# Reordering the setup before and after the row-count loop: one-hot selector prefetch, segment-mask matmuls and the `same` mask

A Trainium2 kernel in raw Bass, reviewed for correctness before it was run.

## The reference

~~~python
import numpy as np
import jax
import jax.numpy as jnp
def _softmax(x, axis=-1):
    return jax.nn.softmax(x, axis=axis)
def _gelu(x):
    return jax.nn.gelu(x, approximate=True)
def _silu(x):
    return jax.nn.silu(x)
def _sigmoid(x):
    return jax.nn.sigmoid(x)
def _layernorm(x, axis=-1, eps=1e-05):
    m = jnp.mean(x, axis=axis, keepdims=True)
    v = jnp.var(x, axis=axis, keepdims=True)
    return (x - m) / jnp.sqrt(v + eps)
def _scatter_add(tgt, idx, src, axis=0):
    return tgt.at[idx].add(src)
def _segment_sum(src, seg, n):
    return jax.ops.segment_sum(src, seg, n)
kernel_name = 'mk_gnn_resnorm_d2_gnn_r8_a79f28'
def setup_inputs(seed: int=0):
    np.random.seed(seed)
    _w = jnp.asarray
    def _rec_inputs():
        import jax
        import jax.numpy as jnp
        _gk = jax.random.key(seed)
        x = -0.000202 + 1 * jax.random.normal(jax.random.fold_in(_gk, 1), (12500, 64), jnp.float32)
        src = jax.random.randint(jax.random.fold_in(_gk, 2), (200000,), 0, 12500, jnp.int32)
        dst = jnp.minimum((12500 * jax.random.uniform(jax.random.fold_in(_gk, 3), (200000,)) ** 2.0).astype(jnp.int32), 99999)
        _o = jnp.argsort(dst, stable=True)
        src = src[_o]
        dst = dst[_o]
        edge_attr_16 = 0.000196303 + 1.00016 * jax.random.normal(jax.random.fold_in(_gk, 12), (200000, 16), jnp.float32)
        edge_attr_32 = -9.77346e-05 + 0.999888 * jax.random.normal(jax.random.fold_in(_gk, 13), (200000, 32), jnp.float32)
        return (x, src, dst, edge_attr_16, edge_attr_32)
    x, src, dst, edge_attr_16, edge_attr_32 = _rec_inputs()
    def _L0_gnn_setup():
        import jax, jax.numpy as jnp
        import numpy as np
        N, E = (12500, 200000)
        IN_DIM, OUT_DIM, EDGE_DIM, H = (64, 64, 16, 4)
        HD = OUT_DIM // H
        NEG_SLOPE = 0.2
        EPS_SOFTMAX = 1e-08
        EPS_LN = 1e-05
        key = jax.random.key(seed)
        ks = jax.random.split(key, 8)
        return {'x': jax.random.normal(ks[0], (N, IN_DIM), jnp.float32), 'edge_index': jax.random.randint(ks[1], (2, E), 0, N, jnp.int64 if jax.config.jax_enable_x64 else jnp.int32), 'edge_attr': jax.random.normal(ks[2], (E, EDGE_DIM), jnp.float32), 'W_node': jax.random.normal(ks[3], (IN_DIM, OUT_DIM), jnp.float32) / np.sqrt(IN_DIM), 'W_edge': jax.random.normal(ks[4], (EDGE_DIM, H), jnp.float32) / np.sqrt(EDGE_DIM), 'attn_src': jax.random.normal(ks[5], (H, HD), jnp.float32), 'attn_dst': jax.random.normal(ks[6], (H, HD), jnp.float32), 'ln_gamma': jnp.ones((OUT_DIM,), jnp.float32), 'ln_beta': jnp.zeros((OUT_DIM,), jnp.float32)}
    _L0_gnn_all = _L0_gnn_setup()
    _L0_gnn_in = {k: v for k, v in _L0_gnn_all.items() if k in ('W_node', 'W_edge', 'attn_src', 'attn_dst', 'ln_gamma', 'ln_beta')}
    del _L0_gnn_all
    def _L1_gnn_setup():
        import jax, jax.numpy as jnp
        import numpy as np
        N_NODES = 12500
        N_EDGES = 200000
        NODE_F = 64
        EDGE_F = 32
        OUT_F = 64
        HIDDEN = 2 * OUT_F
        IN_F = 2 * NODE_F + EDGE_F
        key = jax.random.key(seed)
        ks = jax.random.split(key, 8)
        nodes = jax.random.normal(ks[0], (N_NODES, NODE_F), dtype=jnp.float32)
        edges = jax.random.normal(ks[1], (N_EDGES, EDGE_F), dtype=jnp.float32)
        senders = jax.random.randint(ks[2], (N_EDGES,), 0, N_NODES, dtype=jnp.int32)
        receivers = jax.random.randint(ks[3], (N_EDGES,), 0, N_NODES, dtype=jnp.int32)
        W1 = jax.random.normal(ks[4], (IN_F, HIDDEN), dtype=jnp.float32) / np.sqrt(IN_F)
        b1 = jnp.zeros((HIDDEN,), dtype=jnp.float32)
        W2 = jax.random.normal(ks[5], (HIDDEN, OUT_F), dtype=jnp.float32) / np.sqrt(HIDDEN)
        b2 = jnp.zeros((OUT_F,), dtype=jnp.float32)
        Wn = jax.random.normal(ks[6], (NODE_F, OUT_F), dtype=jnp.float32) / np.sqrt(NODE_F)
        bn = jnp.zeros((OUT_F,), dtype=jnp.float32)
        return {'nodes': nodes, 'edges': edges, 'senders': senders, 'receivers': receivers, 'W1': W1, 'b1': b1, 'W2': W2, 'b2': b2, 'Wn': Wn, 'bn': bn}
    _L1_gnn_all = _L1_gnn_setup()
    _L1_gnn_in = {k: v for k, v in _L1_gnn_all.items() if k in ('W1', 'b1', 'W2', 'b2', 'Wn', 'bn')}
    del _L1_gnn_all
    return {'x': x, 'src': src, 'dst': dst, 'edge_attr_16': edge_attr_16, 'edge_attr_32': edge_attr_32, 'L0_gnn_W_node': _L0_gnn_in['W_node'], 'L0_gnn_W_edge': _L0_gnn_in['W_edge'], 'L0_gnn_attn_src': _L0_gnn_in['attn_src'], 'L0_gnn_attn_dst': _L0_gnn_in['attn_dst'], 'L0_gnn_ln_gamma': _L0_gnn_in['ln_gamma'], 'L0_gnn_ln_beta': _L0_gnn_in['ln_beta'], 'L1_gnn_W1': _L1_gnn_in['W1'], 'L1_gnn_b1': _L1_gnn_in['b1'], 'L1_gnn_W2': _L1_gnn_in['W2'], 'L1_gnn_b2': _L1_gnn_in['b2'], 'L1_gnn_Wn': _L1_gnn_in['Wn'], 'L1_gnn_bn': _L1_gnn_in['bn']}
def reference(x, src, dst, edge_attr_16, edge_attr_32, L0_gnn_W_node, L0_gnn_W_edge, L0_gnn_attn_src, L0_gnn_attn_dst, L0_gnn_ln_gamma, L0_gnn_ln_beta, L1_gnn_W1, L1_gnn_b1, L1_gnn_W2, L1_gnn_b2, L1_gnn_Wn, L1_gnn_bn):
    import jax
    import jax.numpy as jnp
    def _L0_gnn_ref(x, edge_index, edge_attr, W_node, W_edge, attn_src, attn_dst, ln_gamma, ln_beta):
        import jax, jax.numpy as jnp
        import numpy as np
        N, E = (12500, 200000)
        IN_DIM, OUT_DIM, EDGE_DIM, H = (64, 64, 16, 4)
        HD = OUT_DIM // H
        NEG_SLOPE = 0.2
        EPS_SOFTMAX = 1e-08
        EPS_LN = 1e-05
        n = x.shape[0]
        src, dst = (edge_index[0], edge_index[1])
        h = (x @ W_node).reshape(n, H, HD)
        a_src_node = jnp.einsum('nhd,hd->nh', h, attn_src)
        a_dst_node = jnp.einsum('nhd,hd->nh', h, attn_dst)
        e_score = edge_attr @ W_edge
        attn = a_src_node[src] + a_dst_node[dst] + e_score
        attn = jnp.where(attn >= 0, attn, NEG_SLOPE * attn)
        attn_max = jnp.zeros((n, H), attn.dtype).at[dst].max(attn)
        attn = jnp.exp(attn - attn_max[dst])
        attn_sum = jnp.zeros((n, H), attn.dtype).at[dst].add(attn)
        attn = attn / (attn_sum[dst] + EPS_SOFTMAX)
        msg = h[src] * attn[:, :, None]
        out = jnp.zeros((n, H, HD), h.dtype).at[dst].add(msg).reshape(n, OUT_DIM)
        y = out + h.reshape(n, OUT_DIM)
        mu = jnp.mean(y, axis=-1, keepdims=True)
        var = jnp.mean((y - mu) ** 2, axis=-1, keepdims=True)
        return (y - mu) * jax.lax.rsqrt(var + EPS_LN) * ln_gamma + ln_beta
    def _L1_gnn_ref(nodes, edges, senders, receivers, W1, b1, W2, b2, Wn, bn):
        import jax, jax.numpy as jnp
        import numpy as np
        N_NODES = 12500
        N_EDGES = 200000
        NODE_F = 64
        EDGE_F = 32
        OUT_F = 64
        HIDDEN = 2 * OUT_F
        IN_F = 2 * NODE_F + EDGE_F
        n_nodes = nodes.shape[0]
        sender_features = nodes[senders]
        receiver_features = nodes[receivers]
        concat = jnp.concatenate([sender_features, receiver_features, edges], axis=-1)
        h = jax.nn.relu(concat @ W1 + b1)
        messages = h @ W2 + b2
        aggregated = jax.ops.segment_sum(messages, receivers, num_segments=n_nodes)
        degree = jax.ops.segment_sum(jnp.ones((receivers.shape[0],), dtype=messages.dtype), receivers, num_segments=n_nodes)
        aggregated = aggregated / jnp.maximum(degree, 1.0)[:, None]
        new_nodes = aggregated + (nodes @ Wn + bn)
        return new_nodes
    edge_index = jnp.stack([src, dst])
    x = _layernorm(x + _L0_gnn_ref(x, edge_index, edge_attr_16, L0_gnn_W_node, L0_gnn_W_edge, L0_gnn_attn_src, L0_gnn_attn_dst, L0_gnn_ln_gamma, L0_gnn_ln_beta), axis=-1)
    x = _layernorm(x + _L1_gnn_ref(x, edge_attr_32, src, dst, L1_gnn_W1, L1_gnn_b1, L1_gnn_W2, L1_gnn_b2, L1_gnn_Wn, L1_gnn_bn), axis=-1)
    return x
_drawn_inputs = setup_inputs
def setup_inputs(seed=0):
    import zlib
    import numpy as np
    out = dict(_drawn_inputs(seed))
    spreads = {'L0_gnn_ln_gamma': (1.0, 0.2),
     'L0_gnn_ln_beta': (0.0, 0.1),
     'L1_gnn_b1': (0.0, 0.1),
     'L1_gnn_b2': (0.0, 0.1),
     'L1_gnn_bn': (0.0, 0.1)}
    factors = {}
    for name, (base, spread) in spreads.items():
        noise = np.random.default_rng([zlib.crc32(name.encode()), seed]).standard_normal(out[name].shape)
        drawn = base * np.exp(spread * noise) if base else spread * noise
        out[name] = jnp.asarray(drawn.astype(out[name].dtype))
    for name, factor in factors.items():
        out[name] = (out[name] * factor).astype(out[name].dtype)
    return out
~~~

## The kernel before

This version passed the check below.

Parts that the change does not touch are left out, as marked.

~~~python
from contextlib import ExitStack
import concourse.bass as bass
from concourse import mybir
F32 = mybir.dt.float32
BF16 = mybir.dt.bfloat16
I32 = mybir.dt.int32
ALU = mybir.AluOpType
ACT = mybir.ActivationFunctionType
AX = mybir.AxisListType
P = 128
N, E = 12500, 200000
D, H, HD = 64, 4, 16
F16, F32E = 16, 32
HID = 128
RECV = HID + D
SLOPE, EPS_SOFTMAX, EPS_LN = 0.2, 1e-8, 1e-5
LANE = 1568
NE = P * LANE
NB = 100
NP = P * NB
NC = 10
QUADS = [(0, 4), (4, 8), (8, NC)]
NPC = NC // 2
NK = NB // NC
REAL_Q = N // NB
ROW = D + 2 * H
ZCOL, MCOL = D, D + H
# ... lines 28 to 34 left out
BANK = 512
LOW = BANK - 1
HIGH = LANE - LOW
G1E = P // F32E
WEIGHT_DMAS_0, WEIGHT_DMAS_1 = 3, 9
XPARTS = 5
TABS = 4
ZERO_COLS = 2048
NOWHERE = 1 << 20
def build(nc, x, xT2, src, dst, e16g, e32g, W_node2, W_nodeT2, attn2, W_edge_bd, W1e_bd, W1n, gamma, beta,
          b1, W2, b2, bn, out):
    table0 = nc.dram_tensor("table0", (NP, ROW), F32).ap()
    dst_term = nc.dram_tensor("dst_term", (NE, H), F32).ap()
    rows0 = nc.dram_tensor("rows0", (NE, ROW), F32).ap()
    table1s = nc.dram_tensor("table1s", (NP, HID), F32).ap()
    table1d = nc.dram_tensor("table1d", (NP, HID), F32).ap()
    recv_term = nc.dram_tensor("recv_term", (NE, HID), F32).ap()
    rows1 = nc.dram_tensor("rows1", (NE, HID), F32).ap()
# ... lines 53 to 62 left out
    with ExitStack() as ctx:
        ctx.enter_context(nc.allow_non_contiguous_dma(reason="one column of the small tables: a few elements"))
        def sb(name, shape, dt=F32):
            return ctx.enter_context(nc.sbuf_tensor(name, shape, dt))
        def sem(name):
            return ctx.enter_context(nc.semaphore(name))
        ps = ctx.enter_context(nc.psum_tensor("ps", [P, 8, 512], F32))
# ... lines 70 to 139 left out
        LW = LANE + 2
# ... lines 141 to 177 left out
        PAIRS = NB // 2
# ... lines 179 to 230 left out
        TABG = [min(3, PAIRS - 3 * g) for g in range((PAIRS + 2) // 3)]
        COLS = [(c, min(BANK, LANE + 1 - c)) for c in range(0, LANE + 1, BANK)]
        @block.sync
        def _(sp):
            for a, b in ((wnT2[:, :], W_nodeT2), (acat[:, :], attn2), (w0[:, :], W_node2)):
                sp.dma_start(a, b).then_inc(weights_in, 16)
            for i in range(XPARTS):
                w = NB // 2 * P // XPARTS
                sp.dma_start(node_wide[:, i * w:i * w + w], xT2[:, i * w:i * w + w]).then_inc(xT_in[i], 16)
            sp.dma_start(dst_i, dst).then_inc(dst_in, 16)
            sp.wait_ge(cleared, 1)
            sp.dma_start(ends_i[0:P - 1, 1:2], dst[1:P, 0:1]).then_inc(nexts_in, 16)
# ... lines 243 to 338 left out
        def _(pool):
# ... lines 340 to 342 left out
            pool.memset(upto[:, 0:1], 0.0)
            pool.memset(ones[:, :], 1.0)
            pool.memset(ident[:, :], 0.0)
            pool.memset(eps[:, :], EPS_LN).then_inc(cleared, 1)
            pool.wait_ge(cleared, 2)
            pool.affine_select(out=ident[:, :], in_=ident[:, :], compare_op=ALU.not_equal, fill=1.0, base=0,
                               pattern=[[-1, P]], channel_multiplier=1)
            pool.affine_select(out=earlier[:, :], in_=ones[:, :], compare_op=ALU.is_gt, fill=0.0, base=0,
                               pattern=[[-1, P]], channel_multiplier=1)
            pool.iota(iota_q[:, :, :], pattern=[[1, NC], [NB, P]], base=0, channel_multiplier=0,
                      allow_small_or_imprecise_dtypes=True)
            pool.iota(node_id[:, :], pattern=[[1, NB]], base=0, channel_multiplier=NB, allow_small_or_imprecise_dtypes=True)
# ... lines 355 to 363 left out
            def gather0(slot):
                for u in range(C0):
                    pool.indirect_dma_start(G0[slot][:, u, :], None, table0,
                                            bass.IndirectOffsetOnAxis(ap=ix[slot][:, u:u + 1], axis=0)).then_inc(gathered0[slot], 16)
            for r in range(TABS):
                pool.wait_ge(tab_st[r], 16 * len(range(r, len(TABG), TABS)))
            pool.wait_ge(ends_ready, 1)
            pool.indirect_dma_start(lane_rows[:, :], None, table0,
                                    bass.IndirectOffsetOnAxis(ap=ends_i[:, 0:1], axis=0)).then_inc(lane_terms_in, 16)
            def gather_columns(lo, hi):
                for t in range(lo, hi):
                    slot, u = divmod(t, C0)
                    if u == 0:
                        pool.wait_ge(ix0_ready, slot + 1)
                    pool.indirect_dma_start(G0[slot][:, u, :], None, table0,
                                            bass.IndirectOffsetOnAxis(ap=ix[slot][:, u:u + 1], axis=0)).then_inc(gathered0[slot], 16)
            def scatter_terms(lo, hi):
                for b in range(lo, hi):
                    pool.indirect_dma_start(dst_term, bass.IndirectOffsetOnAxis(ap=start_idx[:, b:b + 1], axis=0),
                                            a_dst[:, b, :], None, bounds_check=NE - 1, oob_is_err=False).then_inc(terms_scattered, 16)
            gather_columns(0, C0)
            pool.wait_ge(terms_zeroed, 64)
# ... lines 386 to 405 left out
            def gather_last(r, rows, RG, done):
                for b in range(NC):
                    pool.indirect_dma_start(RG[r][:, b, :], None, rows,
                                            bass.IndirectOffsetOnAxis(ap=end_ix[r][:, b:b + 1], axis=0)).then_inc(done[r], 16)
            def scatter_first(r):
                for b in range(NC):
                    pool.indirect_dma_start(recv_term, bass.IndirectOffsetOnAxis(ap=start_ix[r][:, b:b + 1], axis=0),
                                            PDs[r][:, b, :], None, bounds_check=NE - 1, oob_is_err=False).then_inc(pds_scattered[r], 16)
            for par in range(2):
                pool.wait_ge(rows0_stored[par], 16 * (1 + K0 // 2 + (1 - par)))
# ... lines 416 to 442 left out
            def gather1(slot):
                for u in range(C1):
                    pool.indirect_dma_start(G1[slot][:, u, :], None, table1s,
                                            bass.IndirectOffsetOnAxis(ap=ix[slot][:, u:u + 1], axis=0)).then_inc(gathered1[slot], 16)
            for r in range(2):
                pool.wait_ge(pss_stored[r], 16 * (NK // 2 + 1))
                pool.wait_ge(pds_stored[r], 16 * (NK // 2 + 1))
            pool.indirect_dma_start(X1[3][:, C1 - 1, :], None, table1d,
                                    bass.IndirectOffsetOnAxis(ap=ends_i[:, 0:1], axis=0)).then_inc(lane_recv_in, 16)
            for slot in range(RING1):
                pool.wait_ge(ix1_ready, slot + 1)
                gather1(slot)
            pool.reg_mov(gather_turn, RING1 + 1)
            pool.reg_mov(free_turn, 1)
            with pool.Fori(0, K1 // RING1 - 1) as it:
                for slot in range(RING1):
                    pool.wait_ge(nodes_ready, 1)
                    pool.wait_ge(ix1_ready, gather_turn)
                    pool.wait_ge(relu_done, free_turn)
                    pool.reg_add(gather_turn, gather_turn, 1)
                    pool.reg_add(free_turn, free_turn, 1)
                    gather1(slot)
            for s in range(RING1):
                pool.wait_ge(rows1_stored[s], 16 * (K1 // RING1 + 1))
            for r in range(2):
                pool.wait_ge(end1_ix_ready, r + 1)
                gather_last(r, rows1, RG1, rg1_in)
            pool.reg_mov(gather_turn, 3)
            with pool.Fori(0, NK // 2 - 1) as it:
                for r in range(2):
                    pool.wait_ge(nodes_ready, 1)
                    pool.wait_ge(end1_ix_ready, gather_turn)
                    pool.reg_add(gather_turn, gather_turn, 1)
                    gather_last(r, rows1, RG1, rg1_in)
        @block.tensor
        def _(pe):
            def mm(out_, lhsT, rhs, start=True, stop=True):
                return pe.matmul(out_, lhsT, rhs, start=start, stop=stop)
            pe.wait_ge(weights_in, 16 * WEIGHT_DMAS_0)
            mm(ps[:, 7, 0:2 * H], wnT2[:, :], acat[:, :]).then_inc(fused_mm, 1)
            pe.wait_ge(fused_in, 1)
            for g, m in enumerate(TABG):
                if g >= 4:
                    pe.wait_ge(tab_out, g - 3)
                for j in range(m):
                    pair = 3 * g + j
                    if pair % (PAIRS // XPARTS) == 0:
                        pe.wait_ge(xT_in[pair // (PAIRS // XPARTS)], 16)
                    last = mm(ps[:, g % 4, j * 2 * ROW:(j + 1) * 2 * ROW], node_wide[:, pair * P:pair * P + P], w0[:, :])
                last.then_inc(tab_mm, 1)
            pe.wait_ge(seg_mm, 1)
            mm(ps[:, 7, 128:256], ones[:, :], below[:, 0, :]).then_inc(fused_mm, 1)
            pe.wait_ge(seg_mm, 2)
            pe.transpose(ps[:, 7, 256:384], same_seg[:, :], ident[:, :]).then_inc(fused_mm, 1)
            pe.wait_ge(seg_mm, 3)
            pe.wait_ge(tab_out, len(TABG))
            with pe.Fori(0, NK // 2) as it:
                for r in range(2):
                    pe.wait_ge(onehot_ready, it * 2 + (r + 1))
                    for b in range(NC):
                        pe.wait_ge(row_free[b % 2], it * (2 * NC) + (r * NC + b // 2 * 2 + 2))
                        for c, w in COLS:
                            o = ps[:, 4 * (b % 2) + c // BANK, 0:w]
                            mm(o, onehot[r][:, b, :], dst_hi[:, c:c + w], True, False)
                            last = mm(o, onehot[r][:, b, :], dst_lo[:, c:c + w], False, True)
                        last.then_inc(row_ready[b % 2], 1)
            for s in range(2):
                pe.wait_ge(row_free[s], NB + 2)
            def scores(c, par, it2):
                pe.wait_ge(e16_in[par], it2 * 16 + 16)
                pe.wait_ge(edge_mm_free, c + 1)
                for g in range(4):
                    last = mm(ps[:, par, 32 * g:32 * g + 32], edge_terms[par][:, g, :], we_bd[:, :])
                last.then_inc(edge_mm, 1)
            with pe.Fori(0, K0 // 2) as it:
                for par in range(2):
                    scores(it * 2 + par, par, it)
            scores(K0 - 1, 0, K0 // 2)
            for step in range(2):
                pe.wait_ge(carry_ready, step + 1)
                for h in range(H):
                    if step == 0:
                        last = mm(ps[:, 2, h * P:h * P + P], ones[:, :], big_a[:, h, :])
                    else:
                        last = pe.transpose(ps[:, 3, h * P:h * P + P], big_c[:, h, :], ident[:, :])
                last.then_inc(carry_mm, 1)
            pe.wait_ge(carry_ready, 3)
            tail = R0[0][:, C0 - 1, :]
            for h in range(H):
                mm(ps[:, 4, h * HD:h * HD + HD], big_b[:, h, :], tail[:, h * HD:h * HD + HD])
                last = mm(ps[:, 4, ZCOL + h:ZCOL + h + 1], big_b[:, h, :], tail[:, ZCOL + h:ZCOL + h + 1])
            last.then_inc(carry_mm, 1)
            pe.wait_ge(carry_ready, 4)
            def carry(k):
                pe.wait_ge(sel_ready, k + 1)
                pe.wait_ge(cc_ready, k + 1)
                for b in range(NC):
                    last = mm(ps[:, b // 5, (b % 5) * ROW:(b % 5 + 1) * ROW], carry_sel[:, b, :], carry0[:, :])
                last.then_inc(carried, 1)
            def project(k, r, next_carry):
                def turned(g):
                    pe.transpose(ps[:, 2 + (r + g) % 2, 0:P], x1c[r][:, 2 * g:2 * g + 2, :].rearrange("p a b -> p (a b)"),
                                 ident[:, :]).then_inc(x1T_mm, 1)
                pe.wait_ge(x1_ready, k + 1)
                turned(0)
                for g in range(NPC):
                    turn = (r + g) % 2
                    if g + 1 < NPC:
# ... lines 551 to 553 left out
                    for j in range(2):
                        last = mm(ps[:, 4 + turn, j * HID:(j + 1) * HID], x1T[turn], w1n[:, j, 0:HID])
                    last.then_inc(send_mm, 1)
                    pe.wait_ge(pds_out, k * NPC + (g + 1))
                    for j in range(2):
                        o = ps[:, 6 + turn, j * RECV:(j + 1) * RECV]
                        mm(o, x1T[turn], w1n[:, j, HID:HID + RECV], True, False)
                        last = mm(o, ones[0:1, :], bias_row[:, :], False, True)
                    last.then_inc(recv_mm, 1)
                    if g == 2 and next_carry:
# ... lines 564 to 575 left out
            def edge1(c, s, it):
                pe.wait_ge(e32_in[s], it * 16 + 16)
                pe.wait_ge(pre_ready, c + 1)
                for g in range(2):
                    last = mm(ps[:, 2 * s + g, :], edge_terms[s][:, g, :], w1e_bd[:, :])
                last.then_inc(edge1_mm, 1)
            with pe.Fori(0, K1 // RING1) as it:
# ... lines 583 to 585 left out
            pe.wait_ge(pre_ready, K1 + RING1)
            mm(ps[:, 0, 0:P], H1[(K1 - 1) % RING1][:, C1 - 1, :], same_segT[:, :]).then_inc(carry1_mm, 1)
            pe.wait_ge(carry1_cp, 1)
            mm(ps[:, 1, 0:D], rgT[0][:, 0:P], w2[:, :]).then_inc(carry1_mm, 1)
            pe.wait_ge(carry1_cp, 2)
            def node1(k, r, it):
                pe.wait_ge(rg1_in[r], it * (16 * NC) + 16 * NC)
                pe.wait_ge(rgT_ready, k * len(QUADS) + len(QUADS))
                for n, (lo, hi) in enumerate(QUADS):
                    for b in range(lo, hi):
                        last = pe.transpose(ps[:, 4 + n, (b - lo) * P:(b - lo + 1) * P], RG1[r][:, b, :], ident[:, :])
                    last.then_inc(rgT_mm, 1)
                pe.wait_ge(sel1_ready, k + 1)
                pe.wait_ge(agg_used, k + 1)
                for n, (lo, hi) in enumerate(QUADS):
                    pe.wait_ge(rgT_ready, k * len(QUADS) + (n + 1 + len(QUADS)))
                    for b in range(lo, hi):
                        o = ps[:, 2 * r + b // 5, (b % 5) * D:(b % 5 + 1) * D]
                        mm(o, rgT[n][:, (b - lo) * P:(b - lo + 1) * P], w2[:, :], True, False)
                        last = mm(o, carry_sel[:, b, :], carry1[:, :], False, True)
                last.then_inc(agg_mm, 1)
            with pe.Fori(0, NK // 2) as it:
# ... lines 608 to 610 left out
        def _(act):
            def ix_copy(slot, cols, width, ready):
                act.activation(ix[slot][:, 0:width], src_idx[:, cols], ACT.Copy).then_inc(ready, 1)
            for s in range(2):
                act.sem_inc(row_free[s], 1)
            act.sem_inc(pss_out, 2)
            act.sem_inc(cc_ready, 1)
            act.wait_ge(src_in, 16)
            for slot in range(RING0):
                ix_copy(slot, slice(slot * C0, slot * C0 + C0), C0, ix0_ready)
            act.wait_ge(ends_ready, 1)
            rows = [ps[:, 4 * i:4 * i + 4, :].rearrange("p a b -> p (a b)") for i in range(2)]
            with act.Fori(0, NB // 2) as j:
                for i in range(2):
                    act.wait_ge(row_ready[i], j + 1)
                    act.activation(junk_a[i][:, 0:HIGH], rows[i][:, BANK:LANE + 1], ACT.Sign, bias=node_half[:, bass.ds(j * 2 + i, 1)],
                                   scale=-1.0, accum_out=sign_sum[:, bass.ds(j * 2 + i, 1)]).then_inc(row_free[i], 1)
            def turn0(c, slot, copies):
# ... lines 629 to 637 left out
            for slot in range(RING1):
                ix_copy(slot, slice(slot * C1, slot * C1 + C1), C1, ix1_ready)
            act.wait_ge(carry_exp, 1)
            act.activation(big_c, big_b, ACT.Exp).then_inc(carry_exp, 1)
# ... lines 642 to 648 left out
            def project(k, r, pairs):
# ... lines 650 to 653 left out
                for g in pairs:
                    turn = (r + g) % 2
                    pair = slice(2 * g, 2 * g + 2)
                    if g == 0:
                        transposed(0)
# ... lines 659 to 674 left out
            def turn(k, r, it, last=False):
                act.wait_ge(e8_ready, k + 1)
                act.activation(f8, e8, ACT.Exp).then_inc(f8_ready, 1)
                if r is not None:
                    slots(k - 1, r, it)
                    project(k - 1, r, (0, 1, 2))
                root(k * 2, var_ready, std_ready)
                if not last:
                    carries_out(k + 1)
                if r is not None:
                    project(k - 1, r, (3, 4))
                root(k * 2 + 1, var_ready, std_ready)
            spare = act.alloc_register("spare")
            act.reg_mov(spare, 0)
            carries_out(0)
            turn(0, None, None)
            with act.Fori(0, NK // 2 - 1) as it:
                for r in range(2):
# ... lines 693 to 722 left out
        def _(dve):
            done = [0]
            def link(ins):
                done[0] += 1
                ins.then_inc(dv, 1)
                dve.wait_ge(dv, done[0])
            tt, ts, stt, scan = dve.tensor_tensor, dve.tensor_scalar, dve.scalar_tensor_tensor, dve.tensor_tensor_scan
            for s in range(2):
                dve.sem_inc(row_free[s], 1)
            dve.sem_inc(edge_mm_free, 2)
            dve.sem_inc(pds_out, 2)
            dve.sem_inc(cc_free, 1)
            dve.sem_inc(pre_ready, RING1)
            dve.sem_inc(agg_used, 2)
            dve.sem_inc(x1T_mm, NPC)
            dve.sem_inc(rgT_ready, len(QUADS))
            dve.memset(end_idx[:, NB:NB + 2 * NC], 0)
            dve.memset(R0[1][:, C0 - 1, :], 0.0).then_inc(rows0_ready, 1)
            dve.wait_ge(fused_mm, 1)
            dve.tensor_copy(w0[0:D, D:ROW], ps[0:D, 7, 0:2 * H])
            dve.tensor_copy(w0[D:2 * D, ROW + D:2 * ROW], ps[D:2 * D, 7, 0:2 * H]).then_inc(fused_in, 1)
            for g, m in enumerate(TABG):
                dve.wait_ge(tab_mm, g + 1)
                if g >= TABS:
                    dve.wait_ge(tab_st[g % TABS], 16 * (g // TABS))
                bank = ps[:, g % 4, 0:2 * m * ROW].rearrange("p (b c) -> p b c", c=ROW)
                dve.tensor_copy(a_dst[:, 6 * g:6 * g + 2 * m, :], bank[:, :, MCOL:ROW])
                dve.tensor_copy(tab0[g % TABS][:, 0:2 * m, :], bank).then_inc(tab_out, 1)
            dve.wait_ge(dst_in, 16)
            dve.wait_ge(nexts_in, 32)
            dve.wait_ge(consts, 1)
            dve.tensor_copy(ends_i[:, 0:1], dst_i[:, 0:1])
            link(dve.tensor_copy(ends_i[:, 3:4], dst_i[:, LANE - 1:LANE]))
            dve.tensor_copy(ends[:, 0:4], ends_i[:, :])
            link(dve.tensor_copy(ends[:, 4:5], ends_i[:, 0:1]))
            link(dve.memset(ends[0:1, 4:5], -1.0))
            link(tt(ends[:, 5:6], ends[:, 0:1], ends[:, 1:2], ALU.is_equal))
            link(stt(ends[:, 5:6], ends[:, 5:6], float(4 * NP), ends[:, 0:1], ALU.mult, ALU.add))
            for table, col in ((firsts, 5), (nexts, 1), (lows, 4)):
                ts(table[:, :], k10[:, :], ends[:, col:col + 1], -1.0, ALU.subtract, ALU.mult)
            link(ts(split_i, dst_i, 0xFF, None, ALU.bitwise_and))
            link(dve.tensor_copy(dst_lo[:, 1:LANE + 1], split_i))
            link(ts(split_i, dst_i, 0xFF00, None, ALU.bitwise_and))
            dve.tensor_copy(dst_hi[:, 1:LANE + 1], split_i)
            link(ts(node_half[:, :], node_id[:, :], 0.5, None, ALU.add))
            def lanes_hot(k, r):
                link(ts(below[:, :, :], iota_q[:, :, :], lows[:, k], None, ALU.is_ge))
                stt(onehot[r], iota_q[:, :, :], nexts[:, k], below[:, :, :], ALU.is_lt, ALU.mult).then_inc(onehot_ready, 1)
            lanes_hot(slice(0, 1), 0)
            link(dve.tensor_copy(node_half[:, 0:1], node_half[:, 0:1]))
            lanes_hot(slice(1, 2), 1)
            link(tt(same[:, 1:LANE], dst_i[:, 1:LANE], dst_i[:, 0:LANE - 1], ALU.is_equal))
            link(tt(same[:, 0:1], ends[:, 0:1], ends[:, 2:3], ALU.is_equal))
            ends_done = dve.tensor_copy(tmp_nb[:, 0:1], node_half[:, 0:1])
            ends_done.then_inc(ends_ready, 1)
            ts(below[:, 0, :], ident[:, :], ends[:, 3:4], None, ALU.mult).then_inc(seg_mm, 1)
            dve.wait_ge(fused_mm, 2)
            stt(same_seg[:, :], ps[:, 7, 128:256], ends[:, 0:1], earlier[:, :], ALU.is_equal, ALU.mult).then_inc(seg_mm, 1)
            dve.wait_ge(fused_mm, 3)
            dve.tensor_copy(same_segT[:, :], ps[:, 7, 256:384]).then_inc(seg_mm, 1)
            rows = [ps[:, 4 * i, :] for i in range(2)]
            STEPSC = 6
            with dve.Fori(0, NK // 2) as it:
                for r in range(2):
                    for b in range(NC):
                        col = it * (2 * NC) + (r * NC + b)
                        dve.wait_ge(row_ready[b % 2], it * NC + (r * NC // 2 + b // 2 + 1))
                        ts(junk_v[b % 2][:, 0:LOW], rows[b % 2][:, 1:BANK], node_id[:, bass.ds(col, 1)], 0.0, ALU.is_le, ALU.add,
                           accum_out=upto[:, bass.ds(col + 1, 1)])
                        ts(row_base[:, bass.ds(col, 1)], rows[b % 2][:, 0:1], float(LANE), HIGH / 2, ALU.mult,
                           ALU.add).then_inc(row_free[b % 2], 1)
                    for i in range(2):
                        dve.wait_ge(row_free[i], it * (2 * NC) + (r * NC + NC + 2))
                    counts = upto[:, bass.ds(it * (2 * NC) + (r * NC + 1), NC)]
                    before = upto[:, bass.ds(it * (2 * NC) + r * NC, NC)]
                    n = [0]
                    def step(ins):
                        n[0] += 1
                        ins.then_inc(dvc, 1)
                        dve.wait_ge(dvc, it * (2 * STEPSC) + (r * STEPSC + n[0]))
                    chunk_cols = bass.ds(it * (2 * NC) + r * NC, NC)
                    step(stt(counts, sign_sum[:, chunk_cols], 0.5, counts, ALU.mult, ALU.add))
                    step(tt(counts, counts, row_base[:, chunk_cols], ALU.add))
                    t10 = tmp_nb[:, 0:NC]
                    step(tt(t10, counts, before, ALU.subtract))
                    step(ts(t10, t10, 1.0, None, ALU.min))
                    step(ts(t10, t10, -float(NOWHERE), float(NOWHERE), ALU.mult, ALU.add))
                    tt(start_idx[:, bass.ds(it * (2 * NC) + r * NC, NC)], t10, before, ALU.add).then_inc(starts_ready, 1)
                    step(ts(below[:, :, :], iota_q[:, :, :], lows[:, bass.ds(it * 2 + (r + 2), 1)], None, ALU.is_ge))
                    stt(onehot[r], iota_q[:, :, :], nexts[:, bass.ds(it * 2 + (r + 2), 1)], below[:, :, :],
                        ALU.is_lt, ALU.mult).then_inc(onehot_ready, 1)
                    assert n[0] == STEPSC
            link(ts(tmp_nb[:, :], upto[:, 1:NB + 1], 1.0, 0.0, ALU.subtract, ALU.max))
            dve.tensor_copy(end_idx[:, 0:NB], tmp_nb[:, :]).then_inc(upto_ready, 1)
            dve.wait_ge(upto_ready, 1)
            dve.wait_ge(starts_ready, NK)
            dve.wait_ge(wraps_in, 16)
            link(tt(degree[:, :], upto[:, 1:NB + 1], upto[:, 0:NB], ALU.subtract))
            link(ts(has[:, :], degree[:, :], 1.0, None, ALU.min))
            link(ts(degree[:, :], degree[:, :], 1.0, None, ALU.max))
            link(dve.reciprocal(inv_deg[:, :], degree[:, :]))
            link(tt(inv_deg[:, :], inv_deg[:, :], has[:, :], ALU.mult))
            link(ts(tmp_nb[:, :], has[:, :], -float(NOWHERE), float(NOWHERE), ALU.mult, ALU.add))
            link(tt(tmp_nb[:, :], tmp_nb[:, :], upto[:, 0:NB], ALU.add))
            link(dve.tensor_copy(start_idx[:, 0:1], tmp_nb[:, 0:1]))
            dve.tensor_copy(end_ix[0][:, :], end_idx[:, 0:NC])
            link(dve.tensor_copy(end_ix[1][:, :], end_idx[:, NC:2 * NC]))
            dve.sem_inc(nodes_ready, 1)
            dve.sem_inc(end_ix_ready, 2)
            terms = node_wide[:, 0:LANE * H].rearrange("p (t h) -> p t h", h=H)
            dve.wait_ge(terms_in, 16)
            dve.wait_ge(lane_terms_in, 16)
            for h in range(H):
                last = scan(terms[:, :, h], same[:, :], terms[:, :, h], lane_rows[:, MCOL + h:MCOL + h + 1], ALU.mult, ALU.add)
            link(last)
            dve.wait_ge(rows0_ready, 1)
            def wide(ap, shape):
                return ap.to_broadcast(shape)
            def turn0(c, slot, it):
                par = slot % 2
                G, R, before = G0[slot], R0[par], R0[1 - par][:, C0 - 1, :]
                same_c = same[:, bass.ds(c * C0, C0)]
                M = R[:, :, MCOL:ROW]
                dve.wait_ge(gathered0[slot], it * (16 * C0) + 16 * C0)
                tt(score[:, :, :], G[:, :, D:D + H], terms[:, bass.ds(c * C0, C0), :], ALU.add).then_inc(dv0, 1)
                dve.wait_ge(dv0, c * 4 + 1)
                dve.wait_ge(edge_mm, c + 1)
                tt(score[:, :, :], score[:, :, :], ps[:, par, 0:C0 * H].rearrange("p (t h) -> p t h", h=H), ALU.add).then_inc(edge_mm_free, 1)
                dve.wait_ge(edge_mm_free, c + 3)
                stt(score[:, :, :], score[:, :, :], SLOPE, score[:, :, :], ALU.mult, ALU.max).then_inc(dv0, 1)
                dve.wait_ge(dv0, c * 4 + 2)
                dve.wait_ge(rows0_stored[par], it * 32 + (16 * (slot // 2) + 16))
                for h in range(H):
                    last = scan(R[:, :, MCOL + h], same_c, score[:, :, h], before[:, MCOL + h:MCOL + h + 1], ALU.mult, ALU.max)
                last.then_inc(dv0, 1)
                dve.wait_ge(dv0, c * 4 + 3)
                tt(expo[:, :, 0:H], score[:, :, :], M, ALU.subtract)
                tt(expo[:, 1:C0, H:2 * H], M[:, 0:C0 - 1, :], M[:, 1:C0, :], ALU.subtract)
                tt(expo[:, 0, H:2 * H], before[:, MCOL:ROW], M[:, 0, :], ALU.subtract).then_inc(expo_ready, 1)
                dve.wait_ge(wq_ready, c + 1)
                tt(wq[:, :, H:2 * H], wq[:, :, H:2 * H], wide(same_c.unsqueeze(2), [P, C0, H]), ALU.mult)
                feats = G[:, :, 0:D].rearrange("p t (h d) -> p t h d", d=HD)
                tt(feats, feats, wide(wq[:, :, 0:H].unsqueeze(3), [P, C0, H, HD]), ALU.mult).then_inc(dv0, 1)
                dve.wait_ge(dv0, c * 4 + 4)
                dve.wait_ge(rows0_ready, c + 1)
                for f in range(D):
                    scan(R[:, :, f], wq[:, :, H + f // HD], G[:, :, f], before[:, f:f + 1], ALU.mult, ALU.add)
                for h in range(H):
                    last = scan(R[:, :, ZCOL + h], wq[:, :, H + h], wq[:, :, h], before[:, ZCOL + h:ZCOL + h + 1], ALU.mult, ALU.add)
# ... lines 872 to 878 left out
            for h in range(H):
                last = ts(big_a[:, h, :], ident[:, :], tail[:, MCOL + h:MCOL + h + 1], None, ALU.mult)
            last.then_inc(carry_ready, 1)
            dve.wait_ge(carry_mm, 1)
            seg4 = wide(same_seg[:, :].unsqueeze(1), [P, H, P])
            link(tt(big_a, ps[:, 2, :].rearrange("p (h l) -> p h l", l=P), seg4, ALU.mult))
            link(dve.tensor_reduce(mc, big_a, AX.X, ALU.max))
# ... lines 886 to 893 left out
            def choose(k, ready):
                ts(carry_sel[:, :, :], iota_q[:, :, :], firsts[:, bass.ds(k, 1)], None, ALU.is_equal).then_inc(ready, 1)
            def norm(chain, turn, variance, std):
                chain(dve.tensor_reduce(mu, ya, AX.X, ALU.add))
                chain(ts(mu, mu, 1.0 / D, None, ALU.mult))
                chain(tt(ya, ya, wide(mu.unsqueeze(2), [P, NC, D]), ALU.subtract))
                chain(tt(sq, ya, ya, ALU.mult))
# ... lines 901 to 903 left out
            def chained(sem_, start, steps):
                n = [0]
                def chain(ins):
                    n[0] += 1
                    ins.then_inc(sem_, 1)
                    dve.wait_ge(sem_, start + n[0])
                def end():
                    assert n[0] == steps, n[0]
                return chain, end
            STEPS0 = 24
            def node0(k, r, it, first=False, more=True):
# ... lines 915 to 928 left out
                chain(tt(z1, z1, z2, ALU.add))
                chain(ts(z1, z1, EPS_SOFTMAX, None, ALU.add))
                chain(dve.reciprocal(z1, z1))
                chain(tt(z1, z1, wide(has[:, bass.ds(k * NC, NC)].unsqueeze(2), [P, NC, H]), ALU.mult))
# ... lines 933 to 937 left out
                chain(tt(heads(sq), heads(cc[:, :, 0:D]), wide(e8[:, :, H:2 * H].unsqueeze(3), [P, NC, H, HD]), ALU.mult))
                dve.sem_inc(cc_free, 1)
                ts(end_ix[r][:, :], end_idx[:, bass.ds(k * NC + 2 * NC, NC)], 1.0, None, ALU.mult).then_inc(end_ix_ready, 1)
                chain(tt(ya, ya, sq, ALU.add))
                chain(tt(ya, ya, hc[r][:, :, 0:D], ALU.add))
# ... lines 943 to 946 left out
                chain(tt(ya, ya, xc[r], ALU.add))
                dve.sem_inc(node0_used, 1)
                norm(chain, k * 2 + 1, var_ready, std_ready)
                if not first:
# ... lines 951 to 954 left out
            for j in range(2):
                own = w1n[D * j:D * j + D, j, 2 * HID:2 * HID + D]
                last = tt(own, own, ident[D * j:D * j + D, D * j:D * j + D], ALU.add)
            last.then_inc(own_term, 1)
            choose(0, sel_ready)
# ... lines 960 to 970 left out
            link(dve.memset(H1[RING1 - 1][:, C1 - 1, :], 0.0))
            dve.sem_inc(rows1_ready, 1)
            dve.wait_ge(lane_recv_in, 16)
            HOLDS, STEPS1 = C1, 2 * C1 - 1
            def turn1(c, s, it, start, first=False, final=False):
# ... lines 976 to 983 left out
                for u in range(C1):
                    if not final:
                        if u:
                            dve.wait_ge(dv1, start + (n - (0 if first else 1)))
                        stt(X[:, u, :], X[:, u - 1, :] if u else Xb[:, C1 - 1, :], same[:, bass.ds(c * C1 + u, 1)],
                            X[:, u, :], ALU.mult, ALU.add).then_inc(dv1, 1)
                        n += 1
                    if not first:
                        if u:
                            dve.wait_ge(dv1, start + (n - (0 if final else 1)))
                        a = stt(Hc[:, u, :], Hc[:, u - 1, :] if u else Hb[:, C1 - 1, :], same[:, bass.ds(c * C1 - C1 + u, 1)],
                                Hc[:, u, :], ALU.mult, ALU.add)
                        if u < C1 - 1:
# ... lines 997 to 1000 left out
                if final:
                    return
                assert n == (HOLDS if first else STEPS1)
                dve.wait_ge(dv1, start + n)
# ... lines 1005 to 1023 left out
            link(dve.tensor_copy(end_ix[1][:, :], end_idx[:, NC:2 * NC]))
            dve.sem_inc(end1_ix_ready, 2)
            dve.wait_ge(carry1_mm, 1)
            dve.tensor_copy(rgT[0][:, 0:P], ps[:, 0, 0:P]).then_inc(carry1_cp, 1)
# ... lines 1028 to 1030 left out
            def node1(k, r, it, more=True):
# ... lines 1032 to 1036 left out
                chain(tt(five(ya), ps[:, 2 * r:2 * r + 2, 0:5 * D].rearrange("p a (b d) -> p a b d", d=D),
                         wide(inv_deg[:, bass.ds(k * NC, NC)].rearrange("p (a b) -> p a b", b=5).unsqueeze(3), [P, 2, 5, D]), ALU.mult))
                dve.sem_inc(agg_used, 1)
                chain(tt(ya, ya, node_wide[:, bass.ds(k * (NC * D), NC * D)].rearrange("p (b d) -> p b d", d=D), ALU.add))
                norm(chain, k, var1_ready, std1_ready)
# ... lines 1042 to 1051 left out
def kernel(**inputs):
# ... lines 1053 to 1058 left out
    def grouped(v, per):
        f = v.shape[1]
        v = lanes(v, 0).reshape(P, LANE // per, per, f)
        return np.ascontiguousarray(v.transpose(2, 3, 1, 0).reshape(per * f, LANE // per, P))
    def placed(shape, blocks):
        m = np.zeros(shape, blocks[0][2].dtype)
        for row, col, v in blocks:
            m[row:row + v.shape[0], col:col + v.shape[1]] = v
        return m
    W1 = a["L1_gnn_W1"]
    arrays = {
# ... lines 1070 to 1076 left out
        "W_nodeT2_d": np.ascontiguousarray(np.tile(a["L0_gnn_W_node"].T, (1, 2))),
# ... lines 1078 to 1087 left out
    args = [nc.dram_tensor(n, v.shape, mybir.dt.from_np(v.dtype), kind="ExternalInput").ap() for n, v in arrays.items()]
    args.append(nc.dram_tensor("out_d", (N, D), F32, kind="ExternalOutput").ap())
# ... lines 1090 to 1092 left out
~~~

## The change

The change shortens the path to the row-count loop. Only the first one-hot selector is built beforehand, and each later one is built on VectorE in the middle of the preceding chunk, so TensorE finds it ready. The equality mask `same`, `same_seg` and `same_segT`, which the loop does not need, move behind it together with their two TensorE operations. `ends_ready` is raised as soon as `ends_i` and `node_half` are complete, which releases ScalarE and GpSimd earlier.

~~~diff
--- before.py
+++ after.py
@@ -489,13 +489,8 @@
                     if pair % (PAIRS // XPARTS) == 0:
                         pe.wait_ge(xT_in[pair // (PAIRS // XPARTS)], 16)
                     last = mm(ps[:, g % 4, j * 2 * ROW:(j + 1) * 2 * ROW], node_wide[:, pair * P:pair * P + P], w0[:, :])
                 last.then_inc(tab_mm, 1)
-            pe.wait_ge(seg_mm, 1)
-            mm(ps[:, 7, 128:256], ones[:, :], below[:, 0, :]).then_inc(fused_mm, 1)
-            pe.wait_ge(seg_mm, 2)
-            pe.transpose(ps[:, 7, 256:384], same_seg[:, :], ident[:, :]).then_inc(fused_mm, 1)
-            pe.wait_ge(seg_mm, 3)
             pe.wait_ge(tab_out, len(TABG))
             with pe.Fori(0, NK // 2) as it:
                 for r in range(2):
                     pe.wait_ge(onehot_ready, it * 2 + (r + 1))
@@ -507,8 +502,12 @@
                             last = mm(o, onehot[r][:, b, :], dst_lo[:, c:c + w], False, True)
                         last.then_inc(row_ready[b % 2], 1)
             for s in range(2):
                 pe.wait_ge(row_free[s], NB + 2)
+            pe.wait_ge(seg_mm, 1)
+            mm(ps[:, 7, 128:256], ones[:, :], below[:, 0, :]).then_inc(fused_mm, 1)
+            pe.wait_ge(seg_mm, 2)
+            pe.transpose(ps[:, 7, 256:384], same_seg[:, :], ident[:, :]).then_inc(fused_mm, 1)
             def scores(c, par, it2):
                 pe.wait_ge(e16_in[par], it2 * 16 + 16)
                 pe.wait_ge(edge_mm_free, c + 1)
                 for g in range(4):
@@ -764,28 +763,30 @@
             link(dve.tensor_copy(dst_lo[:, 1:LANE + 1], split_i))
             link(ts(split_i, dst_i, 0xFF00, None, ALU.bitwise_and))
             dve.tensor_copy(dst_hi[:, 1:LANE + 1], split_i)
             link(ts(node_half[:, :], node_id[:, :], 0.5, None, ALU.add))
+            dve.sem_inc(ends_ready, 1)
+            def not_before(k):
+                return ts(below[:, :, :], iota_q[:, :, :], lows[:, k], None, ALU.is_ge)
             def lanes_hot(k, r):
-                link(ts(below[:, :, :], iota_q[:, :, :], lows[:, k], None, ALU.is_ge))
                 stt(onehot[r], iota_q[:, :, :], nexts[:, k], below[:, :, :], ALU.is_lt, ALU.mult).then_inc(onehot_ready, 1)
+            link(not_before(slice(0, 1)))
             lanes_hot(slice(0, 1), 0)
-            link(dve.tensor_copy(node_half[:, 0:1], node_half[:, 0:1]))
-            lanes_hot(slice(1, 2), 1)
-            link(tt(same[:, 1:LANE], dst_i[:, 1:LANE], dst_i[:, 0:LANE - 1], ALU.is_equal))
-            link(tt(same[:, 0:1], ends[:, 0:1], ends[:, 2:3], ALU.is_equal))
-            ends_done = dve.tensor_copy(tmp_nb[:, 0:1], node_half[:, 0:1])
-            ends_done.then_inc(ends_ready, 1)
-            ts(below[:, 0, :], ident[:, :], ends[:, 3:4], None, ALU.mult).then_inc(seg_mm, 1)
-            dve.wait_ge(fused_mm, 2)
-            stt(same_seg[:, :], ps[:, 7, 128:256], ends[:, 0:1], earlier[:, :], ALU.is_equal, ALU.mult).then_inc(seg_mm, 1)
-            dve.wait_ge(fused_mm, 3)
-            dve.tensor_copy(same_segT[:, :], ps[:, 7, 256:384]).then_inc(seg_mm, 1)
             rows = [ps[:, 4 * i, :] for i in range(2)]
             STEPSC = 6
             with dve.Fori(0, NK // 2) as it:
                 for r in range(2):
+                    n = [0]
+                    def step(ins):
+                        n[0] += 1
+                        ins.then_inc(dvc, 1)
+                        dve.wait_ge(dvc, it * (2 * STEPSC) + (r * STEPSC + n[0]))
                     for b in range(NC):
+                        if b == 1:
+                            dve.wait_ge(onehot_ready, it * 2 + (r + 1))
+                            step(not_before(bass.ds(it * 2 + (r + 1), 1)))
+                        if b == 4:
+                            lanes_hot(bass.ds(it * 2 + (r + 1), 1), 1 - r)
                         col = it * (2 * NC) + (r * NC + b)
                         dve.wait_ge(row_ready[b % 2], it * NC + (r * NC // 2 + b // 2 + 1))
                         ts(junk_v[b % 2][:, 0:LOW], rows[b % 2][:, 1:BANK], node_id[:, bass.ds(col, 1)], 0.0, ALU.is_le, ALU.add,
                            accum_out=upto[:, bass.ds(col + 1, 1)])
@@ -794,29 +795,21 @@
                     for i in range(2):
                         dve.wait_ge(row_free[i], it * (2 * NC) + (r * NC + NC + 2))
                     counts = upto[:, bass.ds(it * (2 * NC) + (r * NC + 1), NC)]
                     before = upto[:, bass.ds(it * (2 * NC) + r * NC, NC)]
-                    n = [0]
-                    def step(ins):
-                        n[0] += 1
-                        ins.then_inc(dvc, 1)
-                        dve.wait_ge(dvc, it * (2 * STEPSC) + (r * STEPSC + n[0]))
                     chunk_cols = bass.ds(it * (2 * NC) + r * NC, NC)
                     step(stt(counts, sign_sum[:, chunk_cols], 0.5, counts, ALU.mult, ALU.add))
                     step(tt(counts, counts, row_base[:, chunk_cols], ALU.add))
                     t10 = tmp_nb[:, 0:NC]
                     step(tt(t10, counts, before, ALU.subtract))
                     step(ts(t10, t10, 1.0, None, ALU.min))
                     step(ts(t10, t10, -float(NOWHERE), float(NOWHERE), ALU.mult, ALU.add))
                     tt(start_idx[:, bass.ds(it * (2 * NC) + r * NC, NC)], t10, before, ALU.add).then_inc(starts_ready, 1)
-                    step(ts(below[:, :, :], iota_q[:, :, :], lows[:, bass.ds(it * 2 + (r + 2), 1)], None, ALU.is_ge))
-                    stt(onehot[r], iota_q[:, :, :], nexts[:, bass.ds(it * 2 + (r + 2), 1)], below[:, :, :],
-                        ALU.is_lt, ALU.mult).then_inc(onehot_ready, 1)
                     assert n[0] == STEPSC
+            dve.wait_ge(starts_ready, NK)
             link(ts(tmp_nb[:, :], upto[:, 1:NB + 1], 1.0, 0.0, ALU.subtract, ALU.max))
             dve.tensor_copy(end_idx[:, 0:NB], tmp_nb[:, :]).then_inc(upto_ready, 1)
             dve.wait_ge(upto_ready, 1)
-            dve.wait_ge(starts_ready, NK)
             dve.wait_ge(wraps_in, 16)
             link(tt(degree[:, :], upto[:, 1:NB + 1], upto[:, 0:NB], ALU.subtract))
             link(ts(has[:, :], degree[:, :], 1.0, None, ALU.min))
             link(ts(degree[:, :], degree[:, :], 1.0, None, ALU.max))
@@ -828,8 +821,16 @@
             dve.tensor_copy(end_ix[0][:, :], end_idx[:, 0:NC])
             link(dve.tensor_copy(end_ix[1][:, :], end_idx[:, NC:2 * NC]))
             dve.sem_inc(nodes_ready, 1)
             dve.sem_inc(end_ix_ready, 2)
+            dve.wait_ge(onehot_ready, NK + 1)
+            link(tt(same[:, 1:LANE], dst_i[:, 1:LANE], dst_i[:, 0:LANE - 1], ALU.is_equal))
+            link(tt(same[:, 0:1], ends[:, 0:1], ends[:, 2:3], ALU.is_equal))
+            ts(below[:, 0, :], ident[:, :], ends[:, 3:4], None, ALU.mult).then_inc(seg_mm, 1)
+            dve.wait_ge(fused_mm, 2)
+            stt(same_seg[:, :], ps[:, 7, 128:256], ends[:, 0:1], earlier[:, :], ALU.is_equal, ALU.mult).then_inc(seg_mm, 1)
+            dve.wait_ge(fused_mm, 3)
+            dve.tensor_copy(same_segT[:, :], ps[:, 7, 256:384]).then_inc(seg_mm, 1)
             terms = node_wide[:, 0:LANE * H].rearrange("p (t h) -> p t h", h=H)
             dve.wait_ge(terms_in, 16)
             dve.wait_ge(lane_terms_in, 16)
             for h in range(H):
~~~

## The check

The check is the build for the chip, then a run in the instruction-level simulator with its race detector on. The run must end, and the outputs must be finite and agree with the reference within bounds. The ways it can end:

A. it passes
B. a data race: two accesses to the same memory (SBUF, PSUM or DRAM) that nothing orders, a PSUM bank conflict among them
C. a semaphore race: a wait that different increments can meet, or an increment or clear that is not ordered with a wait and can change what the wait sees
D. deadlock or hang: instructions wait on each other for ever, whether the build finds the cycle, the simulator stops, or the run times out
E. NaN or inf turns up in an output or on the way
F. wrong values: finite, but they differ from the reference by more than the check allows
G. a read of memory that was never written or still holds another tile's data, or an access out of bounds
H. the build refuses the kernel: no space, an operand or instruction that the hardware rules do not allow, or a check of the builder such as low-precision accumulation
I. the chip stops the program with an error

## The review, before the run

**Selector values and `onehot_ready`.** One increment comes before the loop and one from each of NK = 10 chunks, 11 in all. That matches `dve.wait_ge(onehot_ready, NK + 1)`. Chunk k = 2·it+r builds selector k+1 into `onehot[1-r]`. TensorE waits for k+1 and reads `onehot[r]`, so index and parity agree. The largest table column is now 10; the old code reached 11, so `lows` and `nexts` are wide enough.

**Reuse of `onehot`.** Chunk k at b == 4 overwrites the buffer TensorE read in chunk k-1. VectorE has by then consumed every `row_ready` of chunk k-1, and TensorE completes in order. Safe.

**Reuse of `below`.** At b == 1, `dve.wait_ge(onehot_ready, it * 2 + (r + 1))` waits for the previous `stt` that read it. `step(not_before(...))` then orders the write before the `stt` at b == 4. The final write to `below[:, 0, :]` follows the wait for 11. Safe.

**`dvc` count.** One step at b == 1 plus five after the b loop makes six, equal to `STEPSC`. The base `it * 12 + r * 6` still fits.

**`tmp_nb`.** The old trailing `below` step also protected t10's last read. Within the loop, the next chunk's step at b == 1 completes after the `start_idx` instruction and before t10 is rewritten. After the last chunk, `dve.wait_ge(starts_ready, NK)` now precedes the full `tmp_nb` write. Safe.

**Loop progress.** TensorE needs selector 2 only at chunk 1. VectorE supplies it after four rows of chunk 0, and those rows need only selector 1. `row_free` starts at 2 and gains 10 per chunk, ending at 102 = `NB + 2`. No cycle.

**PSUM bank 7.** Its first reader, the `w0` copy, is closed by `fused_in`. The loop uses bank 7 for the last 33 columns. The moved matmul follows both `row_free[s] >= NB + 2` waits, so ScalarE and VectorE have left the bank. The transpose waits for `seg_mm` 2, after VectorE's read. The wait for `seg_mm` 3 is gone, but the next TensorE writes go to banks 0 and 1. Bank 7 returns in `project`, behind `carry_ready`, which VectorE raises much later in program order. That order also covers TensorE's use of `same_segT`.

**`ends_ready`.** The `sem_inc` follows the link on `node_half`, which orders `ends_i`, `dst_lo` and `dst_hi` as well. The existing `nodes_ready` signal has the same form. The visible waiters need only `ends_i` and `node_half`.

**New TensorE wait.** `scores` now stands behind `seg_mm`, which stands behind VectorE's `wraps_in` wait. This hangs only if the transfer behind `wraps_in` waits for `edge_mm`. The SyncE body is not shown, but VectorE already needed `wraps_in` before its first `turn0`. Unlikely.

**Least trusted place: the lifetime of `dst_i`.** It is now read after the loop by `tt(same[:, 1:LANE], dst_i[:, 1:LANE], ...)`. `dst_i` and `split_i` are used without subscripts, so they may be views of shared storage, and the declarations are not shown. Storage used first in a later phase, or written later by VectorE, would be harmless. An overlay on `junk_a` or a `G0` slot would be overwritten during the loop. In the old order `ends_ready` came after `same` and would have guarded exactly that; now an overlay on a `G0` slot would be a race. An overlay on `junk_v` would give wrong masks. Nothing visible shows such an overlay.

Numerics, shapes and dtypes of the moved instructions are unchanged. `same` is complete before the term scans, its first visible use.

Chances: A 74%, B 11%, C 2%, D 4%, E 1%, F 5%, G 2%, H 1%, I 0%.

Forecast: A.

## The result

The version passed the check.

## An earlier try

An earlier version of this change failed with a data race:

~~~text
RaceCondition: Single-core race (core 0)
WRITE(tmp_nb) without proper synchronization with prior op READ(tmp_nb) which is DVE instruction #335, but this WRITE is only synchronized with DVE instructions through #334.
Prior Instruction I-4511 : DVE TensorTensor out=[dt.int32@start_idx_set:R[DVE_tmp_4512][[100, 128], [1, 10]]] in=[dt.float32@tmp_nb_set:[[100, 128], [1, 10]], dt.float32@upto_set:R[DVE_tmp_4294][[101, 128], [1, 10]]] op=AluOpType.add  update:S[starts_ready]++1
Current Instruction I-4516 : DVE TensorScalarPtr out=[dt.float32@tmp_nb_set:[[100, 128], [1, 100]]] in=[dt.float32@upto_set+1:[[101, 128], [1, 100]], 1, 0] op0=AluOpType.subtract reverse0=False op1=AluOpType.max reverse1=False apply_transpose=False is_tensor_scalar_addr=False is_scalar_tensor_tensor=False is_tensor_tensor_scan=False negate_second_output=False  update:S[dv]++1
~~~

From that version to this one:

~~~diff
--- before.py
+++ after.py
@@ -799,22 +799,22 @@
                     chunk_cols = bass.ds(it * (2 * NC) + r * NC, NC)
                     step(stt(counts, sign_sum[:, chunk_cols], 0.5, counts, ALU.mult, ALU.add))
                     step(tt(counts, counts, row_base[:, chunk_cols], ALU.add))
                     t10 = tmp_nb[:, 0:NC]
                     step(tt(t10, counts, before, ALU.subtract))
                     step(ts(t10, t10, 1.0, None, ALU.min))
                     step(ts(t10, t10, -float(NOWHERE), float(NOWHERE), ALU.mult, ALU.add))
                     tt(start_idx[:, bass.ds(it * (2 * NC) + r * NC, NC)], t10, before, ALU.add).then_inc(starts_ready, 1)
                     assert n[0] == STEPSC
+            dve.wait_ge(starts_ready, NK)
             link(ts(tmp_nb[:, :], upto[:, 1:NB + 1], 1.0, 0.0, ALU.subtract, ALU.max))
             dve.tensor_copy(end_idx[:, 0:NB], tmp_nb[:, :]).then_inc(upto_ready, 1)
             dve.wait_ge(upto_ready, 1)
-            dve.wait_ge(starts_ready, NK)
             dve.wait_ge(wraps_in, 16)
             link(tt(degree[:, :], upto[:, 1:NB + 1], upto[:, 0:NB], ALU.subtract))
             link(ts(has[:, :], degree[:, :], 1.0, None, ALU.min))
             link(ts(degree[:, :], degree[:, :], 1.0, None, ALU.max))
             link(dve.reciprocal(inv_deg[:, :], degree[:, :]))
             link(tt(inv_deg[:, :], inv_deg[:, :], has[:, :], ALU.mult))
             link(ts(tmp_nb[:, :], has[:, :], -float(NOWHERE), float(NOWHERE), ALU.mult, ALU.add))
             link(tt(tmp_nb[:, :], tmp_nb[:, :], upto[:, 0:NB], ALU.add))
             link(dve.tensor_copy(start_idx[:, 0:1], tmp_nb[:, 0:1]))
~~~

## Which parts matter

Each of these was run through the same check:

- the change without its part at lines 493 to 497 (from `pe.wait_ge(seg_mm, 1)`) of the kernel before: deadlocked ("DeadlockException: Deadlock detected! / simulate(): machine quiescent with 11 timeline(s) still parked — deadlock: /   core 0 I-128: parked on SemWait { wait: SyncWait { sync_type: semaphore, id: 130, ant_name: Some("upto_ready"), wait_mode: sem_ge_imm, wait_value: Some(1), wait_reg: None }, receive_overhead_ns: 0 }")
- the change without its part at lines 818 to 832 (from `dve.wait_ge(starts_ready, NK)`) of the kernel before: read memory that it had not written, or went out of bounds ("RuntimeError: Attempt to read data for sbuf tensor same (id: 7) accessed memory that's uninitialized")

## Why

The riskiest place is `tmp_nb` at the end of the row-count loop, and the earlier try decides it. In the kernel before, the last `step` of each chunk was `step(ts(below[:, :, :], ...))`. That wait came after the `start_idx` instruction, so it also covered that instruction's read of `t10`, which is `tmp_nb[:, 0:NC]`.

The change moves the `below` step to `b == 1`. Inside the loop the next chunk's step at `b == 1` still follows the `start_idx` instruction and precedes the next write of `t10`. After the tenth chunk no such step comes.

In the earlier try the next instruction was `link(ts(tmp_nb[:, :], upto[:, 1:NB + 1], ...))`, with `dve.wait_ge(starts_ready, NK)` only behind it. The detector reported the write as synchronized only through #334 while the read was #335. In the passing version that wait stands before the write. Each of the ten chunks raises `starts_ready` once on the `start_idx` instruction itself, so the value 10 means the last read is done.

The second place is the pair of loops on TensorE and VectorE. In code order, `seg_mm` is now first raised after VectorE's loop. TensorE's `pe.wait_ge(seg_mm, 1)` must therefore stand after TensorE's loop.

With lines 493 to 497 left in place, TensorE waits for `seg_mm` before its loop. VectorE waits inside its loop at `dve.wait_ge(row_ready[b % 2], ...)` for rows that TensorE has not begun. That run deadlocked. The printed line shows a timeline parked on `upto_ready`, which VectorE raises only after its loop, so it is a consequence of the cycle. The message does not name the engine.

The third place is `same`. Its writes now stand after `dve.sem_inc(end_ix_ready, 2)` and before the scans that use `same[:, :]`, with each write linked. Without the part at lines 818 to 832, `same` has no writer in the printed code, and the run stopped on an uninitialised read of `same`. So that block is now its writer, and it comes early enough.

The selectors hold by count. One increment of `onehot_ready` precedes the loop and ten occur in it, which gives the 11 in `dve.wait_ge(onehot_ready, NK + 1)`. Chunk k writes selector k+1 into `onehot[1 - r]`. TensorE last read that buffer in chunk k-1, and VectorE has already waited on every `row_ready` of that chunk. Writing to `onehot[r]` instead would overwrite the buffer that TensorE is reading (not run).

PSUM bank 7 is shared. For odd rows the fourth piece of `COLS`, 33 columns wide, lands in it. The moved matmul stands behind `pe.wait_ge(row_free[s], NB + 2)`. Each semaphore starts at 2 and gains 10 per chunk, so 102 means ScalarE and VectorE have left both row buffers. VectorE itself waits in its last chunk for `row_free` to reach 102, before it raises `seg_mm`, so `pe.wait_ge(seg_mm, 1)` gives the same order a second time.

Dropping `pe.wait_ge(seg_mm, 3)` is safe in the printed code, because the next matmuls go to banks 0 and 1, and TensorE returns to bank 7 and first uses `same_segT` only behind `carry_ready`, which VectorE raises after its copy of the transpose.

The runs do not test the early `dve.sem_inc(ends_ready, 1)`, the `onehot_ready` waits or the bank 7 order one by one. For these only the pass of the whole version speaks. No race and no wrong value of the kind that the review feared from an overlay on `dst_i` appeared.

## On a chip

`dve.sem_inc(ends_ready, 1)` is no longer attached to a Vector instruction; the Trainium skill's PSUM page says a sequencer-only increment does not wait for earlier engine work to complete. It is sound for the printed waiters because `link` on `node_half` waits first and the VectorE queue is in order, which rests on the code and on that skill. Nothing shown is a run on a chip, and none measures whether the new order is faster.

## The review in hindsight

The forecast was right. The step that decided it is the `tmp_nb` paragraph: "The old trailing `below` step also protected t10's last read." It then treats the loop and its exit separately and finds `dve.wait_ge(starts_ready, NK)` before the full write. The earlier try failed at exactly this place, with that one line below the write.

Two weaknesses remain. The review named `dst_i` as least trusted, on an overlay that nothing printed showed, while the slip that really occurred, in the earlier try, was at `tmp_nb`. Its loop progress paragraph reasons only about selectors and `row_free`. It does not say that the early `seg_mm` waits on TensorE had to leave together with VectorE's increments, which the first run with a part left out shows to be necessary.

## What to carry to other kernels

When an instruction with a wait is moved away from the end of a loop body, list every earlier access that its wait also covered, and check the last trip separately from the others. In the earlier try the exit of the loop lost its order while the loop itself raised no complaint. When one engine's signal moves behind a loop, the other engine's wait must move behind its own loop too if the loops feed each other. A moved initialisation must still precede its first reader.
